# A change to a kernel

A Trainium2 kernel in raw Bass. Each change is traced through the code before it is run; then its result is given, and at the end why.

## The inputs

From the reference program:

~~~python
kernel_name = 'mk_gnn_resnorm_d2_gnn_r8_43d098'
~~~

The reference program's inputs, by name, type and shape:

~~~text
x: float32 [6250, 128]
src: int32 [100000]
dst: int32 [100000]
edge_attr_64: float32 [100000, 64]
edge_weight: float32 [100000]
L0_gnn_Wm: float32 [257, 128]
L0_gnn_bm: float32 [128]
L0_gnn_W1: float32 [256, 128]
L0_gnn_b1: float32 [128]
L0_gnn_W2: float32 [128, 128]
L0_gnn_b2: float32 [128]
L1_gnn_node_att_W: float32 [3, 128, 128]
L1_gnn_rel_att_W: float32 [3, 128, 128]
L1_gnn_rel_att_W1: float32 [3, 64, 128]
L1_gnn_rel_att_b1: float32 [3, 128]
L1_gnn_rel_att_W2: float32 [3, 128]
L1_gnn_rel_att_b2: float32 [3]
L1_gnn_node_fc_W: float32 [128, 128]
L1_gnn_node_fc_b: float32 [128]
L1_gnn_edge_fc_W: float32 [64, 64]
L1_gnn_edge_fc_b: float32 [64]
L1_gnn_out_fc_W: float32 [256, 128]
L1_gnn_out_fc_b: float32 [128]
L1_gnn_gate_W: float32 [128, 1]
L1_gnn_gate_b: float32 [1]
~~~

## The kernel

This version passes the check below. Parts that the changes do not touch are left out, as marked.

~~~python
from contextlib import ExitStack
import concourse.bass as bass
from concourse import mybir
F32 = mybir.dt.float32
I32 = mybir.dt.int32
BF16 = mybir.dt.bfloat16
F32R = mybir.dt.float32r
ALU = mybir.AluOpType
ACT = mybir.ActivationFunctionType
X = mybir.AxisListType.X
P = 128
N, E, D, DE, M = 6250, 100000, 128, 64, 3
# ... lines 13 to 17 left out
GJ = 4
NG = 8
# ... lines 20 to 28 left out
ROOT = float(2.0 ** 50)
PAD_DST = 8191
SRC, DST, ST, FIRST, START = 0, P, 2 * P, 3 * P, 3 * P + 1
TW = 3 * P + 8
EP = 784
EC = EP * P
PG = EP // GJ
G4 = GJ * P
EPS = 1e-5
MINIT = -(-(NT - TAIL * GJ) // IJ)
MAXIT = -(-(NT + -(-N // W) - TAIL * GJ) // IJ)
assert MAXIT * IJ + TAIL * GJ <= JP and NBLK == CB * NCH and NT < PAD_DST
GATE_BANKS = (7, 0, 1, 2, 3, 4)
class Count:
    def __init__(self, eng, sem, base=0):
        self.eng, self.sem, self.base, self.n = eng, sem, base, 0
    def add(self, ins):
        self.n += 1
        ins.then_inc(self.sem, 1)
        return self.n
    def wait(self, n=None):
        self.eng.wait_ge(self.sem, self.base + (self.n if n is None else n))
    def link(self, ins):
        self.add(ins)
        self.wait()
class Semaphores:
    def __init__(self, nc):
        self.nc, self.open, self.ended = nc, [], []
    def __call__(self, *names):
        got = [self.nc.alloc_semaphore(n) for n in names]
        self.open += got
        return got
    def kept(self, *names):
        return [self.nc.alloc_semaphore(n) for n in names]
    def clear_ended(self):
        for s in self.ended:
            self.nc.gpsimd.sem_clear(s)
    def phase_over(self):
        for s in self.ended:
            self.nc.release_semaphore(s)
        self.open, self.ended = [], self.open
def tensors(nc, ctx):
    def sb(name, shape, dt=F32):
        return ctx.enter_context(nc.sbuf_tensor(name, shape, dt))
    t = {}
    t["shift_ident"] = sb("shift_ident", [P, 1 + P])
    t["ident"], t["shift"] = t["shift_ident"][:, 1:1 + P], t["shift_ident"][:, 0:P]
    t["pick"] = sb("pick", [P, P + M])
    t["iota_w"] = sb("iota_w", [P, W])
    t["nit"] = sb("nit", [P, 2], I32)
    t["src_col"] = sb("src_col", [P, JP], I32)
    t["rel_col"] = sb("rel_col", [P, JP])
    t["iota_r"] = sb("iota_r", [P, P])
    t["iota_c"] = sb("iota_c", [P, NBLK])
    t["end_idx"] = sb("end_idx", [P, NBLK], I32)
    t["tile_of_job"] = sb("tile_of_job", [P, JC], I32)
    t["hT"] = sb("hT", [P, ACCW])
    t["has_n"] = sb("has_n", [P, NBLK])
    t["gate_n"] = sb("gate_n", [P, NBLK])
    t["acc"] = sb("acc", [P, 5, ACCW])
    t["gate_col"] = sb("gate_col", [P, M, JP])
    late = Carve(t["src_col"][:, :].bitcast(F32))
    t["wout"], t["outb"], t["gb"] = late((1 + M) * P), late(P), late(1)
    t["banks"] = ctx.enter_context(nc.psum_tensor("banks", [P, 8, 512], F32))
    t["psum"] = [t["banks"][:, i, :] for i in range(8)]
# ... lines 94 to 99 stand in the diff
    def __call__(self, cols, dt=F32, parts=P):
        words = cols if dt in (F32, I32) else -(-cols // 2)
        ap = self.region[0:parts, self.at:self.at + words]
        self.at += words
        assert self.at <= self.region.shape[1], self.at
        return ap if dt == F32 else ap.bitcast(dt)
class RunsInput:
    def __init__(self, nc, ctx, new_sems, t):
        (self.edges_loaded, self.weights_loaded, self.x_loaded, self.out_weights_loaded, self.tables_stored) = new_sems.kept(
            "b_edges_loaded", "b_weights_loaded", "b_x_loaded", "b_out_weights_loaded", "b_tables_stored")
        self.gathered = new_sems.kept(*[f"b_gathered{s}" for s in range(RG)])
        self.ca = ca = region(nc, ctx, "b_region", 8190)
        self.cb = cb = Carve(t["acc"][:, 2:5, :].rearrange("p a b -> p (a b)"))
        self.H = cb(HB * ST16 * P).rearrange("p (k f) -> p k f", f=P)
        self.rows = cb(RG * G4).rearrange("p (s j f) -> p s j f", s=RG, j=GJ)
        self.idx, self.wgt, self.rst = ca(EP, I32), ca(EP), ca(EP)
        self.sideI = ca(4, I32)
        self.weT, self.w1, self.be = ca(2 * DE, parts=DE), ca(M * P, parts=DE), ca(1, parts=DE)
        self.b1, self.w2 = ca(M), ca(M)
        self.wwb = ca(P)
        self.wd, self.w1a, self.w1b, self.w2n = ca(P), ca(P), ca(P), ca(P)
        self.bm, self.hb1 = ca(1), ca(1)
        self.b2r = ca(P)
        ow = Carve(t["gate_col"][:, :, :].rearrange("p a b -> p (a b)"))
        self.att, self.rel = ow(M * P), ow(M * P)
        self.o1, self.o2, self.wout = ow(P), ow(P), ow((1 + M) * P)
    def load_edges(self, sp, i):
        by_part = lambda ap, off: ap[off:off + EC].rearrange("(p k) -> p k", p=P)
        for to, src in ((self.idx, by_part(i["src"], 0)), (self.rst.bitcast(I32), by_part(i["dst"], 1)),
                        (self.sideI[:, 0:2], by_part(i["dst"], 0)[:, 0:2]),
                        (self.sideI[:, 2:4], by_part(i["dst"], 1 + EP)[:, 0:2]), (self.wgt, by_part(i["w"], 0))):
            sp.dma_start(to, src).then_inc(self.edges_loaded, 16)
    def load_feature_weights(self, sp, i):
        for to, src in ((self.wwb, i["ww"].partition_broadcast(P)), (self.weT[:, 0:DE], i["weT"]),
                        (self.weT[:, DE:2 * DE], i["weT"]),
                        (self.w1.rearrange("d (m f) -> d m f", m=M), i["w1"].rearrange("m d f -> d m f")),
                        (self.be, i["be"]), (self.hb1, i["b1"]), (self.b1, i["b1T"]), (self.w2, i["w2T"])):
            sp.dma_start(to, src).then_inc(self.weights_loaded, 16)
    def load_out_weights(self, sp, i):
        for to, src in ((self.att.rearrange("p (m f) -> p m f", m=M), i["attT"].rearrange("m j d -> j m d")),
                        (self.rel.rearrange("p (m f) -> p m f", m=M), i["relT"].rearrange("m j d -> j m d")),
                        (self.o1, i["outW"][0:D, :]), (self.o2, i["outW"][D:2 * D, :])):
            sp.dma_start(to, src).then_inc(self.out_weights_loaded, 16)
    def load_node_weights(self, sp, i):
        for to, src in ((self.wd, i["Wm"][0:D, :]), (self.w1a, i["W1"][0:D, :]), (self.w1b, i["W1"][D:2 * D, :]),
                        (self.w2n, i["W2"]), (self.bm, i["bm"]), (self.b2r, i["b2v"].partition_broadcast(P))):
            sp.dma_start(to, src).then_inc(self.x_loaded, 16)
    def gather(self, pool, d, g, j):
        s, k = g % RG, g * GJ + j
        pool.indirect_dma_start(self.rows[:, s, j, :], None, d["B"],
                                bass.IndirectOffsetOnAxis(self.idx[:, k:k + 1], 0)).then_inc(self.gathered[s], 16)
def phase_tables(nc, new_sems, t, i, d, runs):
    with ExitStack() as ctx:
        (ld, ldw, cst, ch, stt, peS, peR, peT, cpT, pb, bcp) = new_sems("a_loaded", "a_ws_loaded", "a_consts", "a_chain", "a_tiles_stored",
            "a_prefix_done", "a_rows_done", "a_transposed", "a_transposed_copied", "a_b_product", "a_b_copied")
        jr, = new_sems.kept("a_jobs_gathered")
        flat = runs.tables_stored
        ldx = new_sems(*[f"a_x_loaded{c}" for c in range(NCH)])
        bst = new_sems("a_b_even_stored", "a_b_odd_stored")
        accf = t["acc"][:, :, :].rearrange("p a b -> p (a b)")
        ca = cb = Carve(accf)
        v3 = lambda ap, a: ap.rearrange("p (a b) -> p a b", a=a)
        dI = v3(ca(TC * P, I32), TC)
        prevI = v3(ca(TC * P, I32), TC)
        srcI = v3(ca(TC * P, I32), TC)
# ... lines 165 to 182 left out
        bank = t["psum"]
        ident, ones = t["ident"], ca(P)
        block = ctx.enter_context(nc.Block())
        @block.gpsimd
        def _(pool):
# ... lines 188 to 192 left out
            c.add(nc.gpsimd.affine_select(out=ident[:, :], in_=ident[:, :], compare_op=ALU.not_equal, fill=1.0,
                                          base=0, pattern=[[-1, P]], channel_multiplier=1))
            c.add(nc.gpsimd.affine_select(out=upper, in_=ones, compare_op=ALU.is_gt, fill=0.0,
# ... lines 196 to 307 left out
        def _(pe):
# ... lines 309 to 324 left out
            for k in range(TC):
                last = nc.tensor.matmul(bank[2 + k // 4][:, k % 4 * P:k % 4 * P + P],
                                        rec[:, k, START:START + 1].to_broadcast([P, P]), ident[:, :],
# ... lines 328 to 332 left out
            nc.tensor.matmul(bank[0][0:JC, 0:P], base, ident[:, :], start=True, stop=True).then_inc(peT, 1)
            pe.wait_ge(ch, CH_BASE)
            for n, field in enumerate((job[:, :, SRC:SRC + P], rel)):
                for half in range(2):
                    if n:
                        pe.wait_ge(cpT, 2 * n - 1 + half)
                    for k in range(4):
                        last = nc.tensor.matmul(bank[2 + half][:, k * P:(k + 1) * P], field[:, half * 4 + k, :],
                                                ident[:, :], start=True, stop=True)
# ... lines 342 to 347 left out
                    act.wait_ge(bst[c % 2], 16 * (c // 2))
                k = 4 + c % 2 * 2
                nc.scalar.activation(bo[c % 2][:, 0:4 * P], bank[k][:, :], ACT.Copy)
                nc.scalar.activation(bo[c % 2][:, 4 * P:CN], bank[k + 1][:, 0:CN - 4 * P], ACT.Copy).then_inc(bcp, 1)
CH_KM = 12
CH_REC = CH_KM + 3 + 1
CH_TJ = CH_REC + 3 + 2 + JC + 1
CH_BASE = CH_TJ + 8 + 1
def group_bases(nc, ring, eng_type, q, count=GJ):
    at = q % NG * GJ
    _, v = nc.values_load_multi_w_load_instructions(
        ring[0:1, at:at + count], engines=[eng_type], min_val=0, max_val=N,
        skip_runtime_bounds_check_because="the table's entries are held to at most N when it is made")
    return v
def iterations(eng, t):
    return eng.value_load(t["nit"][0:1, 0:1], min_val=MINIT, max_val=MAXIT)
def iterations_but_one(eng, t):
    return eng.value_load(t["nit"][0:1, 1:2], min_val=MINIT - 1, max_val=MAXIT - 1)
def gather_rows(nc, pool, t, table, idx, rows, idx_ready, rows_used, rows_turned, weights_turned, gathered, after_first,
                products_done, scored, spread):
    rest = iterations_but_one(pool, t)
    def gathers(q, part=range(GJ)):
        hold(pool)
        for j in part:
            s = q * GJ + j
            pool.indirect_dma_start(rows[:, s, :], None, table,
                                    bass.IndirectOffsetOnAxis(idx[:, s:s + 1], 0)).then_inc(gathered[q], 16)
    pool.wait_ge(idx_ready, NG)
    for q in range(NG):
        if q in PRODUCTS_BY:
            pool.wait_ge(products_done, PRODUCTS_BY[q])
        if q in TURNED_BY:
            pool.wait_ge(rows_turned, TURNED_BY[q] + NG)
        gathers(q)
        if q == 0:
            after_first()
    with pool.Fori(0, rest) as it:
        for q in range(NG):
            pool.wait_ge(rows_turned, it * NG + (NG + q - LAG + 1 + NG))
            pool.wait_ge(idx_ready, it * NG + (NG + q + 1))
            pool.wait_ge(rows_used, it * NG + (NG + q + 1))
            gathers(q, range(0, GJ // 2))
            pool.wait_ge(weights_turned, it * NG + (NG + q - LAGW + 1 + NG))
            gathers(q, range(GJ // 2, GJ))
    for q in range(TAIL):
        pool.wait_ge(idx_ready, rest * NG + (NG + q + 1))
        pool.wait_ge(rows_used, rest * NG + (NG + q + 1))
        gathers(q)
RG = 6
LAG = 3
PRODUCTS_BY = {2: 4, 3: 8, 4: 13}
TURNED_BY = {5: 1, 6: 2, 7: 3}
LAGW = 6
ST16 = 16
LASTST = 4
AHEAD = 3
HB = 3
LEASH = 4
LOOKS_FROM = 12
NE = 8
NEC = -(-PG // NE)
UNITS = PG // 2
UC = NE // 2
assert PG == 2 * UNITS and NE == 2 * UC
MARK_AT, SEL_AT, COUNT_AT, STEP = 2, 0, 7, 2
# ... lines 413 to 418 stand in the diff
def phase_runs(nc, new_sems, t, i, d, runs):
    with ExitStack() as ctx:
        (pre, pre2, ch, ex, flg, hse, tm, ra, dt, gc, ohd, sel, cnt, has, fxi, fxd, enT, enc, enb,
         hr, hrc, gd, h1, h1c, h2, h2d, xbd, owp, owc, ows) = new_sems(*["b_" + n for n in (
                "fold_product", "fold_copied", "chain", "extra_chain", "flag_rows",
                "setup_done", "mlp_product", "relu_done", "dots_done", "gates_copied", "owner_marked",
                "owner_rows", "owner_counted", "counts_shifted", "fix_index", "fix_done",
                "end_turned", "end_scanned", "end_turned_back", "has_rows", "has_copied", "part_done", "hidden",
                "hidden_copied", "hidden_out", "hidden_out_taken", "x_biased", "out_product", "out_copied",
                "out_stored")])
        fg, fsc = new_sems.kept("b_fix_gathered", "b_fix_stored")
        ld, wld, xl, owl, gat = (runs.edges_loaded, runs.weights_loaded, runs.x_loaded, runs.out_weights_loaded, runs.gathered)
        hst = new_sems(*[f"b_runs_stored{s}" for s in range(HB)])
        eld = new_sems("b_even_features_loaded", "b_odd_features_loaded")
        gst = new_sems(*[f"b_gates_stored{s}" for s in range(2)])
        ca, cb, rows, H = runs.ca, runs.cb, runs.rows, runs.H
        other = Carve(t["gate_col"][:, :, :].rearrange("p a b -> p (a b)"))
        rt = [[c(2 * G4) for _ in range(M)] for c in (cb, other)]
        wgt, rst, dF = runs.wgt, runs.rst, ca(EP + 1)
        dI = rst.bitcast(I32)
        ea = cb(2 * UC * G4).rearrange("p (s e) -> p s e", s=2 * UC)
        gout = [cb(G4) for _ in range(2)]
        wf, w2m = ca(M * P), ca(M * W)
        weT, w1, be, b1, w2, wwb, sideI = runs.weT, runs.w1, runs.be, runs.b1, runs.w2, runs.wwb, runs.sideI
        bf = ca(M)
        side = ca(4)
        mine = ca(NBLK), ca(NBLK)
        later = ca(P)
        oh = [ca(P) for _ in range(2)]
        scr = ca(EP)
        cp = ca(2 * NBLK).rearrange("p (a b) -> p a b", a=2)
        cross, pen, single, fix = ca(1), ca(1), ca(1), ca(1)
        fixI = ca(1, I32)
        penrow, crossrow = ca(P), ca(P)
        total, prev = ca(NBLK), ca(NBLK)
        ctot, inn, fixrows, fixed = ca(P), ca(P), ca(P), ca(P)
        wd, w1a, w1b, w2n, bm, hb1, b2r = runs.wd, runs.w1a, runs.w1b, runs.w2n, runs.bm, runs.hb1, runs.b2r
        nhb1 = ca(1)
        hrep, G = cb(G4), cb(G4)
        att, rel, o1, o2, wout = runs.att, runs.rel, runs.o1, runs.o2, runs.wout
        xT = t["hT"]
        negH1 = t["acc"][:, 0, :]
        xb = t["acc"][:, 1, 0:NP].rearrange("p (b f) -> p b f", f=P)
        bank, banks = t["psum"], t["banks"]
        ident = t["ident"]
        two = lambda k, a, z: banks[:, k:k + 2, a:z]
        halves = lambda ap: ap.rearrange("p (h e) -> p h e", h=2)
        block = ctx.enter_context(nc.Block())
        LASTR = 2 * EP
        def all_stored(s):
            n = len(range(s, EP // ST16, HB))
            return 16 * (n + LASTST - 1 if (EP // ST16 - 1) % HB == s else n)
        def r_done(k):
            return 2 * k + 3 if k < EP - 1 else LASTR
        @block.gpsimd
        def _(pool):
            for g in range(AHEAD, PG):
                if g >= RG:
                    pool.wait_ge(ch, r_done(4 * (g - RG) + 3))
                u = g // 2
                for j in range(GJ):
                    if u > LEASH and (g % 2, j) == (0, 0):
                        pool.wait_ge(dt, u - 3 if u >= LOOKS_FROM else u - LEASH)
                    if u >= LOOKS_FROM and (g % 2, j) == (0, 2):
                        pool.wait_ge(tm, M * u - 5)
                    if u >= LOOKS_FROM and (g % 2, j) == (1, 1):
                        pool.wait_ge(tm, M * u - 3)
                    if u >= LOOKS_FROM and (g % 2, j) == (1, 3):
                        pool.wait_ge(dt, u - 2)
                    runs.gather(pool, d, g, j)
            new_sems.clear_ended()
            pool.wait_ge(fxi, 1)
            for s in range(HB):
                pool.wait_ge(hst[s], all_stored(s))
            pool.indirect_dma_start(fixrows, None, d["runs"],
                                    bass.IndirectOffsetOnAxis(fixI[:, 0:1], 0)).then_inc(fg, 16)
            pool.wait_ge(fxd, 1)
            pool.indirect_dma_start(d["runs"], bass.IndirectOffsetOnAxis(fixI[:, 0:1], 0), fixed, None
                                    ).then_inc(fsc, 16)
            pool.wait_ge(fsc, 16)
        @block.sync
        def _(sp):
            sp.wait_ge(owc, 1)
            sp.dma_start(d["wout"], wout).then_inc(ows, 16)
            for b in range(EP // ST16):
                s = b % HB
                steps = ST16 if b < EP // ST16 - 1 else ST16 // LASTST
                for a in range(0, ST16, steps):
                    sp.wait_ge(ch, r_done(ST16 * b + a + steps - 1))
                    sp.dma_start(d["runs"][0:EC, :].rearrange("(p k) f -> p k f", p=P)
                                 [:, ST16 * b + a:ST16 * b + a + steps, :],
                                 H[:, s * ST16 + a:s * ST16 + a + steps, :]).then_inc(hst[s], 16)
                if b == 1:
                    sp.wait_ge(runs.tables_stored, (1 + 1 + 1 + GJ + 1) * 16)
                    sp.dma_start(xb.rearrange("p b f -> p (b f)"), i["xrow"]).then_inc(xl, 16)
            for s in range(HB):
                sp.wait_ge(hst[s], all_stored(s))
            sp.wait_ge(xl, 7 * 16)
        @block.tensor
        def _(pe):
            pe.wait_ge(wld, 8 * 16)
            nc.tensor.matmul(bank[0][:, 0:M * P], weT, w1, start=True, stop=True)
            for m in range(M):
                last = nc.tensor.matmul(bank[1][:, m:m + 1], w1[:, m * P:(m + 1) * P], be, start=True, stop=True)
            last.then_inc(pre, 1)
            pe.wait_ge(flg, 1)
            nc.tensor.matmul(bank[2][:, 0:P], cross.to_broadcast([P, P]), ident[:, :], start=True, stop=True)
            nc.tensor.matmul(bank[2][:, P:2 * P], pen.to_broadcast([P, P]), ident[:, :], start=True, stop=True
                             ).then_inc(pre, 1)
            pe.wait_ge(owl, 4 * 16)
            for k in range(M):
                nc.tensor.matmul(bank[3][:, 0:P], att[:, k * P:(k + 1) * P], o1, start=(k == 0), stop=(k == M - 1))
            for m in range(M):
                last = nc.tensor.matmul(bank[3][:, (1 + m) * P:(2 + m) * P], rel[:, m * P:(m + 1) * P], o2,
                                        start=True, stop=True)
# ... lines 534 to 543 stand in the diff
                        last = nc.tensor.matmul(bank[4 + n % 2 * 2 + h][:, :],
                                                wf[h * DE:(h + 1) * DE, m * P:(m + 1) * P],
# ... lines 546 to 551 stand in the diff
                for m in range(M):
                    for h in range(2):
                        last = nc.tensor.matmul(bank[3][h * W:(h + 1) * W, :], w2m[:, m * W:(m + 1) * W],
                                                rt[u % 2][m][:, h * G4:(h + 1) * G4], start=(m == 0), stop=(m == M - 1))
                last.then_inc(dt, 1)
            def owner_rows(b):
                pe.wait_ge(ohd, b + 1)
                if b:
                    pe.wait_ge(cnt, b)
                nc.tensor.matmul(bank[1][:, 0:EP // 2], oh[b % 2], dF[:, 0:EP // 2], start=True, stop=True)
                nc.tensor.matmul(bank[2][:, 0:EP // 2 + 1], oh[b % 2], dF[:, EP // 2:EP + 1], start=True, stop=True
                                 ).then_inc(sel, 1)
            def hidden_out(c):
                z, n = widths(c)
                pe.wait_ge(h1c, c + 1)
                for k in range(z):
                    last = nc.tensor.matmul(bank[0][:, k * P:(k + 1) * P], negH1[:, c * G4 + k * P:c * G4 + (k + 1) * P],
                                            w2n, start=True, stop=True)
                last.then_inc(h2, 1)
            def shifted_counts():
                pe.wait_ge(cnt, NBLK)
                view = bank[0][:, 0:2 * NBLK].rearrange("p (a b) -> p a b", a=2)
                nc.tensor.matmul(view, t["shift"], cp, start=True, stop=True)
                nc.tensor.matmul(bank[0][0:1, 2 * NBLK:4 * NBLK], ident[:, P - 1:P], cp, start=True, stop=True
                                 ).then_inc(has, 1)
            def node_part(c):
                z, n = widths(c)
                if c == 0:
                    pe.wait_ge(xl, 7 * 16)
                    pe.wait_ge(has, 2)
                else:
                    pe.wait_ge(h2d, c)
                    pe.wait_ge(gd, c)
                for k in range(z):
                    nc.tensor.matmul(bank[0][:, k * P:(k + 1) * P],
                                     t["has_n"][:, 4 * c + k:4 * c + k + 1].to_broadcast([P, P]), ident[:, :],
                                     start=True, stop=True)
                nc.tensor.matmul(bank[1][:, 0:n], wd, xT[:, c * G4:c * G4 + n], start=True, stop=True).then_inc(hr, 1)
            def hidden_part(c):
                z, n = widths(c)
                pe.wait_ge(gd, c + 1)
                if c:
                    pe.wait_ge(h1c, c)
                nc.tensor.matmul(bank[2][:, 0:n], w1a, xT[:, c * G4:c * G4 + n], start=True, stop=False)
# ... lines 596 to 601 stand in the diff
                    dots(g // 2)
                b, off = divmod(g - SEL_AT, STEP)
                if 0 <= b < NBLK and off == 0:
                    owner_rows(b)
                if g == SHIFT_AT:
                    shifted_counts()
                c, off = divmod(g - PART_PE, PART_STEP)
                if 0 <= c < NC4 and off == 0:
                    node_part(c)
                if 0 <= c < NC4 and off == 2:
                    hidden_part(c)
                if 0 <= c < NC4 and off == 4:
                    hidden_out(c)
            pe.wait_ge(ch, LASTR)
            nc.tensor.transpose(bank[0][:, 0:P], H[:, (EP - 1) % (HB * ST16), :], ident[:, :]).then_inc(enT, 1)
            pe.wait_ge(enc, 1)
            nc.tensor.transpose(bank[1][:, 0:P], inn, ident[:, :]).then_inc(enb, 1)
        @block.scalar
        def _(act):
            def load(k):
                s = k % 2
                act.dma_start(ea[:, s * UC:(s + 1) * UC, :].rearrange("p s e -> p (s e)"), i["ea8"][k, :, :]
                              ).then_inc(eld[s], 16)
            load(0)
            load(1)
            act.wait_ge(pre2, 1)
            def relus(u):
                for m in range(M):
                    n = M * u + m
                    act.wait_ge(tm, n + 1)
                    if m == 0 and u >= 2:
                        act.wait_ge(dt, u - 1)
                    nc.scalar.activation(rt[u % 2][m].rearrange("p (h e) -> p h e", h=2),
                                         two(4 + n % 2 * 2, 0, G4), ACT.Relu, bias=bf[:, m:m + 1]).then_inc(ra, 1)
            def store(u):
                act.wait_ge(gc, u + 1)
                to = d["gates"][2 * u * GJ:2 * (u + 1) * GJ, :].rearrange("(h t) (m e) -> h m t e", h=2, m=M)
                for h in range(2):
                    act.dma_start(to[h], gout[u % 2][h * W:h * W + M, :].rearrange("m (t e) -> m t e", t=GJ)
                                  ).then_inc(gst[u % 2], 16)
            act.wait_ge(owp, 1)
            nc.scalar.activation(wout, bank[3][:, :], ACT.Copy, scale=1.0 / 3.0).then_inc(owc, 1)
            relus(0)
            act.wait_ge(ows, 16)
            for g in range(PG):
                u = g // 2
                if g % 2 == 0:
                    if u + 1 < UNITS:
                        relus(u + 1)
                    act.wait_ge(dt, u + 1)
                    if u >= 2:
                        act.wait_ge(gst[u % 2], 32 * (u // 2))
                    nc.scalar.activation(gout[u % 2][0:2 * W, :], bank[3][0:2 * W, :], ACT.Copy).then_inc(gc, 1)
                    k, at = divmod(u + 1, UC)
                    if at == UC - 1 and k + 2 < NEC:
                        load(k + 2)
                    if u:
                        store(u - 1)
                c, off = divmod(g - PART_PE, PART_STEP)
                if 0 <= c < NC4 and off == 0:
                    z, n = widths(c)
                    act.wait_ge(hr, c + 1)
                    if c:
                        act.wait_ge(gd, c)
                    nc.scalar.activation(hrep[:, 0:n], bank[0][:, 0:n], ACT.Copy).then_inc(hrc, 1)
# ... lines 667 to 675 left out
        def _(dve):
# ... lines 677 to 709 left out
            def extra(g):
# ... lines 711 to 718 left out
                k, off = divmod(g - PART_DVE, PART_STEP)
# ... lines 720 to 778 left out
            def less_hidden(k):
# ... lines 780 to 783 left out
                nc.vector.tensor_tensor(v, v, blocks_view(bank[0], 0, z), ALU.subtract).then_inc(h2d, 1)
# ... lines 785 to 802 left out
def phase_nodes0(nc, new_sems, t, i, d):
    with ExitStack() as ctx:
# ... lines 805 to 829 left out
        bank, banks = t["psum"], t["banks"]
        OUT = [bank[3], bank[7]]
        H = banks[:, 5:7, 0:2 * (P + 1)].rearrange("p a (b f) -> p a b f", f=P + 1)
        ident = t["ident"]
# ... lines 834 to 870 left out
        def _(pe):
            pe.wait_ge(wld, 5 * 16)
            def turn_rows(c):
# ... lines 874 to 877 left out
                for k in range(z):
                    last = nc.tensor.transpose(bank[c % 2][:, k * P:(k + 1) * P], ends[:, 4 * c + k, :], ident[:, :])
# ... lines 880 to 895 left out
            def turn_x1(c):
# ... lines 897 to 900 left out
                for k in range(z):
                    last = nc.tensor.transpose(bank[4][:, k * P:(k + 1) * P], x1[c % 2][:, k, :], ident[:, :])
# ... lines 903 to 912 left out
            def turn_gates(*which):
                for s, b in enumerate(GATE_BANKS):
                    if b in which:
                        for k in range(4):
                            nc.tensor.transpose(bank[b][:, k * P:(k + 1) * P], jg[:, s % 2 * 4 + k, s // 2, :], ident[:, :])
# ... lines 918 to 970 left out
        def _(dve):
# ... lines 972 to 1004 left out
            def copy_h_rows(c):
# ... lines 1006 to 1009 left out
                to = hrow[c % 2].rearrange("p (a b f) -> p a b f", a=2, f=P)
                gate = t["gate_n"][:, 4 * c:4 * c + z]
                if z == 4:
                    nc.vector.tensor_copy(gate.rearrange("p (a b) -> p a b", a=2), H[:, :, :, P])
                    last = nc.vector.tensor_tensor(to, H[:, :, :, 0:P],
                                                   fcbr.unsqueeze(1).unsqueeze(1).to_broadcast([P, 2, 2, P]), ALU.add)
                else:
                    nc.vector.tensor_copy(gate, H[:, 0, 0:z, P])
                    last = nc.vector.tensor_tensor(to[:, 0, 0:z, :], H[:, 0, 0:z, 0:P],
# ... lines 1019 to 1033 left out
def phase_edges(nc, new_sems, t, i, d):
    with ExitStack() as ctx:
        (zero, idxr, tp, hc, wn, sT, pn, mn, sl, lkp, vv, rf, ex, fa, pt, wt, bw, ohs, res, pwl, owl, rpd, hcp, hcc, gsd, ug, ad, sc, ch) = new_sems(
# ... lines 1037 to 1065 left out
        bank, banks = t["psum"], t["banks"]
        TURNED, SCORES, WEIGHTS, BOUNDS = bank[0], bank[1], bank[2], bank[3]
        ident, pick = t["ident"], t["pick"]
# ... lines 1069 to 1074 left out
        CREDIT = NG
        LEAD = 4
        half = NG // 2
        assert TAIL == half
        def over_groups(eng, body):
            for q in range(-LEAD, 0):
                body(0, q, NG)
            last = iterations_but_one(eng, t)
            with eng.Fori(0, last) as it:
                for q in range(NG):
                    body(it, q, NG + NG)
            for q in range(NG + TAIL):
                body(last, q, NG + TAIL)
        def lap(q):
            return q // NG + 1
        @block.gpsimd
        def _(pool):
            def credit():
                for n, (s, per) in enumerate([(hc, 1), (tp, 1), (wn, 1), (sT, 1), (pn, 1), (mn, 1), (sl, 1), (vv, 1),
                                              (rf, 1), (ex, 1), (fa, 1), (pt, 1), (wt, 1), (bw, 1), (ug, 1), (ad, GJ)]):
                    nc.gpsimd.memset(start[:, n:n + 1], 0.0).then_inc(s, per * CREDIT)
            gather_rows(nc, pool, t, d["h"], idx, rows, idxr, ug, tp, pt, gat, credit, hcp, sT, vv)
            new_sems.clear_ended()
        @block.sync
        def _(sp):
            sp.dma_start(gb2, i["b2"].partition_broadcast(P)).then_inc(pwl, 16)
            sp.dma_start(fc, i["fc"]).then_inc(pwl, 16)
            sp.dma_start(fcb, i["fcb"]).then_inc(pwl, 16)
            sp.dma_start(links[:, 0:2 * JP], d["link"].partition_broadcast(P)).then_inc(lk, 16)
            nit = iterations(sp, t)
            def load_rel(it, h):
                sp.wait_ge(rf, it * NG + (half * (h + 1) - NG + CREDIT))
                hold(sp)
                sp.dma_start(relr[:, half * h:half * (h + 1), :].rearrange("p s e -> p (s e)"),
                             d["rel"][:, bass.ds(it * (NG * P) + half * h * P, half * P)].unsqueeze(1)
                             .to_broadcast([GJ, W, half * P])).then_inc(rl[h], 16)
            def load_bases(it, k):
                sp.wait_ge(ad, it * (NG * GJ) + (2 * (k + 1) - NG + CREDIT) * GJ)
                hold(sp)
                sp.dma_start(bases[0:1, 2 * k * GJ:2 * (k + 1) * GJ],
                             d["base"].rearrange("(a n) -> a n", a=1)[:, bass.ds(it * IJ + 2 * k * GJ, 2 * GJ)]
                             ).then_inc(bl[k], 16)
            with sp.Fori(0, nit) as it:
                for h in range(2):
                    load_rel(it, h)
                    load_bases(it, 2 * h)
                    load_bases(it, 2 * h + 1)
            load_rel(nit, 0)
            load_bases(nit, 0)
            load_bases(nit, 1)
            sp.wait_ge(rl[0], nit * 16 + 16)
            sp.wait_ge(rl[1], nit * 16)
            for k in range(NG // 2):
                sp.wait_ge(bl[k], nit * 16 + (16 if k < TAIL // 2 else 0))
            sp.wait_ge(idxr, nit * NG + TAIL)
            hold(sp)
            sp.dma_start(t["wout"], d["wout"]).then_inc(owl, 16)
            sp.dma_start(t["outb"], i["outb"].partition_broadcast(P)).then_inc(owl, 16)
            sp.dma_start(t["gb"], i["gb"].partition_broadcast(P)).then_inc(owl, 16)
            sp.wait_ge(owl, 3 * 16)
        @block.tensor
        def _(pe):
            pe.wait_ge(pwl, 3 * 16)
            for c in range(NC4):
                z, n = widths(c)
                if c >= 2:
                    pe.wait_ge(hcc, c - 1)
                nc.tensor.matmul(bank[5 + c % 2][:, 0:n], fc, t["hT"][:, c * G4:c * G4 + n], start=True, stop=True
# ... lines 1143 to 1178 stand in the diff
                for k in range(1 + M):
                    last = nc.tensor.matmul(Z[q % 2], pick[:, M - k:M - k + P], wts[q % 2][:, :, k, :],
                                            start=(k == 0), stop=(k == M))
                last.then_inc(ug, 1)
            def group(it, q, end):
                if q + 4 < end:
                    turn_rows(it, q + 4)
                if 0 <= q + 3 < end:
                    scores(it, q + 3)
                if 0 <= q + 2 < end:
                    spread(it, q + 2)
                if 0 <= q + 1 < end:
                    turn_weights(it, q + 1)
                if q >= 0:
                    sums(it, q)
            over_groups(pe, group)
        @block.scalar
        def _(act):
            act.wait_ge(pwl, 3 * 16)
            for s, b in enumerate(GATE_BANKS):
                m, half = s // 2, s % 2
                nc.scalar.activation(t["gate_col"][:, m, half * 512:half * 512 + 512], bank[b][:, :], ACT.Sigmoid,
                                     bias=gb2[:, m:m + 1]).then_inc(gsd, 1)
            for c in range(NC4):
                z, n = widths(c)
                act.wait_ge(hcp, c + 1)
                nc.scalar.activation(t["hT"][:, c * G4:c * G4 + n], bank[5 + c % 2][:, 0:n], ACT.Identity, bias=fcb
                                     ).then_inc(hcc, 1)
            act.wait_ge(gsd, 2 * M)
            act.wait_ge(hcc, NC4)
            nc.scalar.activation(t["gate_col"][:, :, :], t["gate_col"][:, :, :], ACT.Exp).then_inc(gsd, 1)
            act.wait_ge(lk, 16)
            act.wait_ge(zero, 2)
            def copy_rows(it, q):
                act.wait_ge(tp, it * NG + (q + 1 + CREDIT))
                act.wait_ge(sT, it * NG + (q - 2 + 1 + CREDIT))
                nc.scalar.activation(hs[q % 2], TURNED, ACT.Copy, scale=-1.0).then_inc(hc, 1)
            def windows(it, q):
                act.wait_ge(bl[q % NG // 2], it * 16 + 16 * lap(q))
                hold(act)
                base = group_bases(nc, bases, mybir.EngineType.Activation, q)
                act.wait_ge(sT, it * NG + (q - 2 + 1 + CREDIT))
                hold(act)
                for j in range(GJ):
                    last = nc.scalar.activation(win[q % 2][:, j * W:(j + 1) * W], t["hT"][:, bass.ds(base[j], W)],
                                                ACT.Copy)
                last.then_inc(wn, 1)
            def link_values(it, q):
                act.wait_ge(rf, it * NG + (q - 2 + 1 + CREDIT))
                act.wait_ge(fa, it * NG + (q - 2 + 1 + CREDIT))
                nc.scalar.activation(lnk[q % 2], links[:, bass.ds(it * (NG * 8) + q * 8, 9)], ACT.Copy
                                     ).then_inc(lkp, 1)
            def rescale(it, q):
                act.wait_ge(bl[q % NG // 2], it * 16 + 16 * lap(q))
                hold(act)
                base = group_bases(nc, bases, mybir.EngineType.Activation, q, 1)
                act.wait_ge(fa, it * NG + (q + 1 + CREDIT))
                act.wait_ge(ad, it * (NG * GJ) + (q + CREDIT) * GJ)
                w = acc[0:1, 4, bass.ds(base[0], 1)]
                nc.scalar.activation(w, w, ACT.Copy, scale=fac[q % 4][0:1, :]).then_inc(res, 1)
                w = acc[:, 0, bass.ds(base[0], 1)]
                nc.scalar.activation(w, w, ACT.Copy, scale=fac[q % 4]).then_inc(res, 1)
            def penalty(it, q):
                s = q % NG
                act.wait_ge(rl[s // (NG // 2)], it * 16 + 16 * lap(q))
                act.wait_ge(mn, it * NG + (q - 2 + 1 + CREDIT))
                nc.scalar.activation(pen[q % 2], relr[:, s, :], ACT.Square, bias=wneg, scale=ROOT).then_inc(pn, 1)
            def copy_weights(it, q):
                act.wait_ge(pt, it * NG + (q + 1 + CREDIT))
                act.wait_ge(ug, it * NG + (q - 2 + 1 + CREDIT))
                nc.scalar.activation(wts[q % 2][:, :, 0, :], WEIGHTS[:, 0:P].rearrange("p (j w) -> p j w", j=GJ),
                                     ACT.Copy).then_inc(wt, 1)
            def weigh(it, q):
                act.wait_ge(rf, it * NG + (q + 1 + CREDIT))
                act.wait_ge(pt, it * NG + (q - 2 + 1 + CREDIT))
                nc.scalar.activation(PT[q % 2], low[q % 2], ACT.Exp, bias=ref[q % 2], scale=-1.0).then_inc(ex, 1)
                act.wait_ge(lkp, it * NG + (q + 1))
                nc.scalar.activation(rp[q % 2], lnk[q % 2][:, 0:1], ACT.Identity, bias=vals[(q - 1) % 2][:, 7:8]
                                     ).then_inc(rpd, 1)
                act.wait_ge(rpd, it * NG + (q + 1))
                nc.scalar.activation(fac[q % 4], rp[q % 2], ACT.Exp, bias=vals[q % 2][:, 0:1], scale=-1.0
                                     ).then_inc(fa, 1)
# ... lines 1261 to 1275 left out
        def _(dve):
# ... lines 1277 to 1296 left out
            def lowest(it, q):
# ... lines 1298 to 1301 left out
                dve.wait_ge(rf, it * NG + (q - 2 + 1 + CREDIT))
                hold(dve)
                nc.vector.tensor_tensor_reduce(low[q % 2], pen[q % 2], SCORES[:, 0:P], 1.0, BIG * 0.5,
                                               ALU.add, ALU.min, vals[q % 2][:, 8:9]).then_inc(mn, 1)
# ... lines 1306 to 1322 left out
            def references(it, q):
# ... lines 1324 to 1327 left out
                dve.wait_ge(rf, it * NG + (q - 1 + 1 + CREDIT))
                dve.wait_ge(lkp, it * NG + (q + 1))
                cc.add(nc.vector.tensor_scalar(selpen[a], sel[a], -BIG, BIG, ALU.mult, ALU.add))
                cc.link(nc.vector.tensor_tensor_scan(fwd, lnk[a][:, 0:8], BOUNDS[:, 0:8], vals[b][:, 7:8],
# ... lines 1332 to 1335 left out
                nc.vector.tensor_tensor_reduce(selpen[a], vals[a], selpen[a], 1.0, BIG * 0.5, ALU.add, ALU.min,
                                               ref[a]).then_inc(rf, 1)
            two_bases = []
            def add_windows(it, q):
# ... lines 1340 to 1347 left out
                for j in range(GJ):
                    if j:
                        dve.wait_ge(ad, at + j)
                    w = acc[:, :, bass.ds(base[j], W)]
                    nc.vector.tensor_tensor(w, w, UZ[q % 2][:, :, j, :], ALU.add).then_inc(ad, 1)
# ... lines 1353 to 1372 left out
def phase_nodes1(nc, new_sems, t, i, d, out):
    with ExitStack() as ctx:
# ... lines 1375 to 1394 left out
        bank = t["psum"]
        ident = t["ident"]
# ... lines 1397 to 1442 left out
        def _(pe):
# ... lines 1444 to 1455 left out
            def turn_sums(to, a, z):
                for b in range(a, z):
                    last = nc.tensor.transpose(to[:, K * b:K * (b + 1)], acc[0:K, 4, b * P:(b + 1) * P], ident[0:K, 0:K])
# ... lines 1459 to 1519 left out
        def _(dve):
# ... lines 1521 to 1537 left out
            def join(c):
                z, n = widths(c)
                dve.wait_ge(bi, c + 1)
                for k in range(1, K):
                    to, before = sA[c % 2], done if k > 1 else None
                    done = []
                    for b in range(z):
                        if before:
                            h_.wait(before[b])
                        last = nc.vector.scalar_tensor_tensor(to[:, b, :], bank_of(c, b, k), rz[:, 4 * c + b, k:k + 1],
                                                              to[:, b, :], ALU.mult, ALU.add)
# ... lines 1549 to 1633 left out
~~~

## The check

Each version is built for the chip and then run in the instruction-level simulator with its race detector on. The run must end, and the outputs must be finite and agree with the reference within bounds. A version can fail by a data race, a semaphore race, a deadlock, NaN or inf, wrong values, a read of memory that it has not written, or a refusal by the build. The simulator fills memory that was never written with NaN and refuses most reads of bytes that still belong to an earlier tile.

## Change 1, to the kernel above

~~~diff
--- before.py
+++ after.py
@@ -94,6 +94,10 @@
     return t
 def region(nc, ctx, name, words):
     return Carve(ctx.enter_context(nc.sbuf_tensor(name, [P, words], F32))[:, :])
+def idle_products(nc, t, to, n):
+    halves = t["ident"].bitcast(BF16)
+    for _ in range(n):
+        nc.tensor.matmul(to, halves[:, 0:P], halves[:, 0:2 * P], start=True, stop=True)
 class Carve:
     def __init__(self, region):
         self.region, self.at = region, 0
@@ -413,6 +417,8 @@
 SHIFT_AT, HAS_AT = 100, 105
 PART_PE, PART_DVE, PART_STEP = 104, 108, 5
 NC4 = -(-NBLK // 4)
+PARTS_END = PART_DVE + PART_STEP * (NC4 - 1) + 6
+IDLE_RUNS, IDLE_EDGES = 4, 2
 def widths(c):
     z = min(4, NBLK - 4 * c)
     return z, z * P
@@ -534,10 +540,15 @@
             last.then_inc(owp, 1)
             pe.wait_ge(pre2, 1)
             pe.wait_ge(owc, 1)
+            def fill(u):
+                if 2 * u < SHIFT_AT - 2 or 2 * u > PARTS_END + 4:
+                    idle_products(nc, t, bank[0][:, 0:2 * P], IDLE_RUNS)
             def mlp(u):
                 pe.wait_ge(eld[u // UC % 2], 16 * (u // UC // 2 + 1))
                 for m in range(M):
                     n = M * u + m
+                    if m == 2:
+                        fill(u)
                     if n >= 2:
                         pe.wait_ge(ra, n - 1)
                     for h in range(2):
@@ -546,6 +557,7 @@
                                                 ea[h * DE:(h + 1) * DE, u % (2 * UC), :], start=True, stop=True)
                     last.then_inc(tm, 1)
             def dots(u):
+                fill(u)
                 pe.wait_ge(ra, 3 * (u + 1))
                 if u:
                     pe.wait_ge(gc, u)
@@ -596,6 +608,8 @@
                 nc.tensor.matmul(bank[2][:, 0:n], w1b, G[:, 0:n], start=False, stop=True).then_inc(h1, 1)
             mlp(0)
             for g in range(PG):
+                if g == PARTS_END:
+                    pe.wait_ge(h2d, NC4)
                 if g % 2 == 0:
                     if g // 2 + 1 < UNITS:
                         mlp(g // 2 + 1)
@@ -1143,36 +1157,43 @@
                                  ).then_inc(hcp, 1)
             pe.wait_ge(hcc, NC4)
             pe.wait_ge(gsd, 2 * M)
+            def fill(to):
+                idle_products(nc, t, to[:, 0:2 * P], IDLE_EDGES)
             def turn_rows(it, q):
                 s = q % NG
+                pe.wait_ge(hc, it * NG + (q - 1 + 1 + CREDIT))
+                fill(TURNED)
                 pe.wait_ge(gat[s], it * 64 + 64 * lap(q))
-                pe.wait_ge(hc, it * NG + (q - 1 + 1 + CREDIT))
                 for j in range(GJ):
                     last = nc.tensor.transpose(TURNED[:, j * P:(j + 1) * P], rows[:, s * GJ + j, :], ident[:, :])
                 last.then_inc(tp, 1)
             def scores(it, q):
+                pe.wait_ge(mn, it * NG + (q - 1 + 1 + CREDIT))
+                fill(SCORES)
                 pe.wait_ge(hc, it * NG + (q + 1 + CREDIT))
                 pe.wait_ge(wn, it * NG + (q + 1 + CREDIT))
-                pe.wait_ge(mn, it * NG + (q - 1 + 1 + CREDIT))
                 for j in range(GJ):
                     last = nc.tensor.matmul(SCORES[j * W:(j + 1) * W, 0:P], win[q % 2][:, j * W:(j + 1) * W],
                                             hs[q % 2][:, j * P:(j + 1) * P], start=True, stop=True)
                 last.then_inc(sT, 1)
             def spread(it, q):
+                pe.wait_ge(rf, it * NG + (q - 1 + 1 + CREDIT))
+                fill(BOUNDS)
                 pe.wait_ge(mn, it * NG + (q + 1 + CREDIT))
                 pe.wait_ge(sl, it * NG + (q + 1 + CREDIT))
-                pe.wait_ge(rf, it * NG + (q - 1 + 1 + CREDIT))
                 nc.tensor.matmul(BOUNDS[:, 0:8], vals[q % 2][:, 8:9].to_broadcast([P, P]), sel[q % 2][:, 0:8],
                                  start=True, stop=True).then_inc(vv, 1)
             def turn_weights(it, q):
+                pe.wait_ge(wt, it * NG + (q - 1 + 1 + CREDIT))
+                fill(WEIGHTS)
                 pe.wait_ge(ex, it * NG + (q + 1 + CREDIT))
-                pe.wait_ge(wt, it * NG + (q - 1 + 1 + CREDIT))
                 nc.tensor.transpose(WEIGHTS[:, 0:P], PT[q % 2], ident[:, :]).then_inc(pt, 1)
             def sums(it, q):
                 s = q % NG
+                pe.wait_ge(ad, it * (NG * GJ) + (q - 2 + 1 + CREDIT) * GJ)
+                fill(bank[5 + q % 2 * 2])
                 pe.wait_ge(wt, it * NG + (q + 1 + CREDIT))
                 pe.wait_ge(bw, it * NG + (q + 1 + CREDIT))
-                pe.wait_ge(ad, it * (NG * GJ) + (q - 2 + 1 + CREDIT) * GJ)
                 for j in range(GJ):
                     nc.tensor.matmul(U[q % 2][:, :, j, :], rows[:, s * GJ + j, :], wts[q % 2][:, j, :, :],
                                      start=True, stop=True)
~~~

### Trace

1. The diff, hunk by hunk.
 - `idle_products` adds `n` matmuls from a BF16 view of `ident` into a given PSUM slice, with `start=True, stop=True` and no semaphore increment.
 - `PARTS_END` and `IDLE_RUNS, IDLE_EDGES = 4, 2` are new constants.
 - `phase_runs`: `fill(u)` targets `bank[0][:, 0:2 * P]`, called in `mlp` at `m == 2` and at the head of `dots`.
 - The PE loop gains `pe.wait_ge(h2d, NC4)` at `g == PARTS_END`.
 - `phase_edges`: in five PE functions the reuse wait moves to the front, then a fill into banks 0, 1, 3, 2 and 5 or 7, then the data waits.

2. Is the operand legal and written? `ident` is columns 1..128 of `shift_ident`, fp32, so the BF16 view has 256 columns starting 4 bytes into the row, aligned for 2-byte elements. `Carve` bitcasts column slices in the same manner. The halves of 1.0 are 0x0000 and 0x3F80, and those of 0.0 are zeros, so all values are finite. The stationary operand is 128 columns, the moving one 256, and the output 256 fp32 = 1 KiB, inside one 2 KiB bank. TensorE writes fp32 PSUM, so this is allowed. `ident` is built in `phase_tables`, and printed PE code already reads it in both later phases.

3. `phase_runs`, first trip. Bank 0 holds the folded product `weT` by `w1`. Could the first fill, in `mlp(0)`, overwrite it before it is copied? PE has passed `pe.wait_ge(pre2, 1)`. The copy itself is left out, but `mlp(0)` reads `wf` with no other wait that covers it except `owc`, which ACT raises only after its own wait for `pre2`, so the copy out of bank 0 is what that wait announces. Until `shifted_counts`, the printed PE writers use bank 1 and 2 (`owner_rows`), 3 (`dots`) and 4 to 7 (`mlp`). Nothing printed reads bank 0 in that span.

4. The lower boundary. At even `g` PE runs `mlp(g//2+1)` and then `dots(g//2)`. With `SHIFT_AT` = 100 the condition is 2u < 98. At g = 94, `mlp(48)` fills (96 < 98); at g = 96, `mlp(49)` does not (98), while `dots(48)` does. At g = 98, `dots(49)` does not. So the last early fill precedes `shifted_counts` at g = 100 on PE; the Trainium skill's PSUM page says matmuls complete in program order and PSUM writes land in issue order. The reader of the counts waits on `has`, raised later still.

5. The upper boundary. N = 6250 gives 49 blocks of 128, so `NC4` = 13 and `PARTS_END` = 108 + 60 + 6 = 174. The last parts run at g = 164, 166 and 168. Late fills need 2u > 178: first `mlp(90)` at g = 178, then `dots(90)` at g = 180. Before these stands the wait for `h2d` >= 13 at g = 174. `less_hidden` raises `h2d` on the very subtract that reads bank 0, once per chunk, matching `node_part`'s `pe.wait_ge(h2d, c)`. Hence the last printed reader of bank 0 has finished. The earlier ACT reader, `hrep`, is ordered by `hrc` and `gd` toward the hidden parts.

6. Can that new wait stop everything? At g = 174 PE has finished `mlp(87)` and `dots(86)`: `tm` = 264, `dt` = 87. Pool for g = 178 and 179 (u = 89) needs `tm` >= 262 and 264 and `dt` >= 86 and 87, all met; it first stalls at g = 180, which needs 265. VectorE therefore can get rows through g = 179. ACT at g = 172 needs `relus(87)` and `dt` >= 87, also met. VectorE's exact step for `less_hidden(12)` is left out, but the old code bounds it. At g = 164 PE waits for chunk 11, five VectorE steps earlier than chunk 12, whereas here PE is ten steps further on. The new wait has five more steps of slack, and chunk 12's `h2` was raised after g = 168. No cycle follows.

7. The tail. The last fills go into bank 0 from `dots(97)`; then `pe.wait_ge(ch, LASTR)` and a transpose into bank 0 on the same queue, with `enT` raised only by the transpose. The order is again PE's own.

8. `phase_edges`, entry. `GATE_BANKS` covers 7, 0, 1, 2, 3, 4, and banks 5 and 6 held the `hT` products. PE passes `hcc` >= `NC4` and `gsd` >= 6 before any fill, and the six sigmoids raise one each. Old gate contents are consumed by then.

9. The moved waits. Could a hoisted wait deadlock? Each function raises its semaphore only after all of its waits, as before; only matmuls without increments sit between them. The set of conditions for progress is unchanged. For q = 0, `hc`, `mn`, `rf` and `wt` need 8, equal to the credit, and `ad` needs 28 of 32.

10. Was some reader of a bank previously covered only by a wait that now comes after the fill?
 - `TURNED`: `copy_rows` reads it and raises `hc` itself. For a middle q = 5 in the loop, `hc` >= it*8 + 13 means group 4 was copied.
 - `SCORES`: `lowest`'s reduce reads it and raises `mn` itself.
 - `BOUNDS`: the scans in `references` precede the reduce that raises `rf`; the printed forward scan is linked.
 - `WEIGHTS`: `copy_weights` reads it and raises `wt`. The VectorE producer of `bw` is left out; if it read `WEIGHTS` directly, the old `ex` wait might have been a hidden cover. Printed code names only the ACT reader, with `wt` as the reuse guard.

11. The `sums` bank. `U` takes 4*4*32 = 512 columns and `Z` 128 more, viewed together as `UZ` with `Z` fifth (`acc[0:1, 4, ...]`). Two contiguous pairs outside banks 0 to 3 fit only as 4-5 and 6-7, so banks 5 and 7 hold `Z`. The fill for q waits for `ad` of q - 2, when all four window additions have read both banks. Does it disturb the other parity? Bank 5 belongs to even q, bank 7 to odd q, so no.

12. Accumulation bits. `first_mm` clears the `has_written` bits of the whole bank on the quadrants the matmul writes, per the Trainium skill's PSUM page. Every fill precedes, on PE, the next group's own `start=True` in that bank, and `Z`'s chain `k = 0..3` opens after its fill. `dots` accumulates in bank 3, which its fill does not touch. The stray columns 128..255 left in those banks are read by nothing printed.

13. Weighing. No printed line gives a race, a cycle or a changed value. The riskiest access is the early fill of `WEIGHTS`, closed for its printed reader by `pe.wait_ge(wt, it * NG + (q - 1 + 1 + CREDIT))`; next is the late fill of bank 0, closed by `pe.wait_ge(h2d, NC4)`. The forecast is that the version passes, with the unseen VectorE lines as the remaining doubt.

Verdict before the run: it passes the check (chance of passing: 84 in 100).

### Result

The version passed the check. It also gave the right result on a Trainium2 chip.

## Why change 1 passed

A near version failed with a data race:

~~~text
PsumBankConflict: PSUM bank conflict (core 0): DVE READ(banks) and the earlier PE WRITE(banks) both use PSUM bank 3, partitions 0-31, and nothing orders them: the earlier instruction is PE instruction #2252 and engine DVE is only synchronized with PE instructions through #2238.
Prior Instruction I-12317 :  PE Matmult out=[dt.float32@banks_set+1664:[[4096, 128], [1, 256]]] in=[dt.bfloat16@shift_ident_set+2:[[258, 128], [1, 256]], dt.bfloat16@shift_ident_set+2:[[258, 128], [1, 128]]] start_tensor_calc=True stop_tensor_calc=True tile_size=(128, 128) tile_position=(0, 0) 
[cut]
~~~

From that version to this one:

~~~diff
--- before.py
+++ after.py
@@ -1158,15 +1158,19 @@
             pe.wait_ge(hcc, NC4)
             pe.wait_ge(gsd, 2 * M)
+            def fill(to):
+                idle_products(nc, t, to[:, 0:2 * P], IDLE_EDGES)
             def turn_rows(it, q):
                 s = q % NG
+                pe.wait_ge(hc, it * NG + (q - 1 + 1 + CREDIT))
+                fill(TURNED)
                 pe.wait_ge(gat[s], it * 64 + 64 * lap(q))
-                pe.wait_ge(hc, it * NG + (q - 1 + 1 + CREDIT))
                 for j in range(GJ):
                     last = nc.tensor.transpose(TURNED[:, j * P:(j + 1) * P], rows[:, s * GJ + j, :], ident[:, :])
                 last.then_inc(tp, 1)
             def scores(it, q):
+                pe.wait_ge(mn, it * NG + (q - 1 + 1 + CREDIT))
+                fill(SCORES)
                 pe.wait_ge(hc, it * NG + (q + 1 + CREDIT))
                 pe.wait_ge(wn, it * NG + (q + 1 + CREDIT))
-                pe.wait_ge(mn, it * NG + (q - 1 + 1 + CREDIT))
                 for j in range(GJ):
                     last = nc.tensor.matmul(SCORES[j * W:(j + 1) * W, 0:P], win[q % 2][:, j * W:(j + 1) * W],
@@ -1174,18 +1178,21 @@
                 last.then_inc(sT, 1)
             def spread(it, q):
+                pe.wait_ge(rf, it * NG + (q - 1 + 1 + CREDIT))
+                fill(BOUNDS)
                 pe.wait_ge(mn, it * NG + (q + 1 + CREDIT))
                 pe.wait_ge(sl, it * NG + (q + 1 + CREDIT))
-                pe.wait_ge(rf, it * NG + (q - 1 + 1 + CREDIT))
                 nc.tensor.matmul(BOUNDS[:, 0:8], vals[q % 2][:, 8:9].to_broadcast([P, P]), sel[q % 2][:, 0:8],
                                  start=True, stop=True).then_inc(vv, 1)
             def turn_weights(it, q):
+                pe.wait_ge(wt, it * NG + (q - 1 + 1 + CREDIT))
+                fill(WEIGHTS)
                 pe.wait_ge(ex, it * NG + (q + 1 + CREDIT))
-                pe.wait_ge(wt, it * NG + (q - 1 + 1 + CREDIT))
                 nc.tensor.transpose(WEIGHTS[:, 0:P], PT[q % 2], ident[:, :]).then_inc(pt, 1)
             def sums(it, q):
                 s = q % NG
+                pe.wait_ge(ad, it * (NG * GJ) + (q - 2 + 1 + CREDIT) * GJ)
+                fill(bank[5 + q % 2 * 2])
                 pe.wait_ge(wt, it * NG + (q + 1 + CREDIT))
                 pe.wait_ge(bw, it * NG + (q + 1 + CREDIT))
-                pe.wait_ge(ad, it * (NG * GJ) + (q - 2 + 1 + CREDIT) * GJ)
                 for j in range(GJ):
                     nc.tensor.matmul(U[q % 2][:, :, j, :], rows[:, s * GJ + j, :], wts[q % 2][:, j, :, :],
@@ -1195,21 +1202,14 @@
                                             start=(k == 0), stop=(k == M))
                 last.then_inc(ug, 1)
-            def fill():
-                idle_products(nc, t, BOUNDS[:, P:3 * P], IDLE_EDGES)
             def group(it, q, end):
                 if q + 4 < end:
-                    fill()
                     turn_rows(it, q + 4)
                 if 0 <= q + 3 < end:
-                    fill()
                     scores(it, q + 3)
                 if 0 <= q + 2 < end:
-                    fill()
                     spread(it, q + 2)
                 if 0 <= q + 1 < end:
-                    fill()
                     turn_weights(it, q + 1)
                 if q >= 0:
-                    fill()
                     sums(it, q)
             over_groups(pe, group)
~~~

The easiest place to break is bank 3 in `phase_edges`. VectorE reads `BOUNDS[:, 0:8]` in `references`, and the idle matmuls of `fill(BOUNDS)` on TensorE write the same bank without raising a semaphore. `spread` now runs `pe.wait_ge(rf, it * NG + (q - 1 + 1 + CREDIT))` and only then `fill(BOUNDS)`. `rf` is raised by the reduce that follows the printed, linked scan, so group q - 1 has been read by then. The fill also stands before the product that raises `vv`, so a reader that waits for that product is ordered after the fill as well.

The near version called `fill()` on `BOUNDS[:, P:3 * P]` ahead of all five functions, outside any wait for `rf`. Its message fits: `banks_set+1664` is 3 * 512 + 128, bank 3 from column 128, written by a bfloat16 idle matmul while "nothing orders" the DVE read: the matmul is PE instruction #2252, and DVE is synchronized with PE only through #2238. The DVE instruction is not named; likely a scan in `references`. Other columns gave no protection: the message counts the bank and partitions 0-31, and the Trainium skill's PSUM page likewise guards by bank and quadrant, not by address.

The other four fills follow the same rule: each writes the bank its function is about to overwrite, behind that bank's reuse wait (`hc`, `mn`, `wt`, `ad`). In `phase_runs`, `pe.wait_ge(h2d, NC4)` guards the late fills of bank 0.

The trace in hindsight. The forecast was right. Step 10 decided it, pairing each filled bank with the wait its reader raises; it covers the near version's bank 3.

Step 12 is false in "The stray columns 128..255 left in those banks": in bank 3 the product writes only columns 0 to 7, so 8..255 stay, and in bank 0 the four transposes overwrite all 512, so none stay. Its conclusion stands.

Among the steps that rested on left-out lines are step 3 (what `pre2` announces), step 10 (whether the producer of `bw` reads `WEIGHTS`) and step 11 (the banks of `U` and `Z`, and W = 32). The pass shows that the simulator found no conflict or wrong value there, without confirming those layouts; the right result on the chip is separate evidence.

To carry over. When filler matmuls are added to keep TensorE busy, check for each one that the wait released by the last reader of its whole PSUM bank stands before it on the queue, even where the columns differ, and that the product whose semaphore the next reader waits for stands after it.
